# A change to a kernel

A Trainium2 kernel in Tile for eight cores. Each change is traced through the code before it is run; then its result is given, and at the end why.

## The inputs

From the reference program:

~~~python
kernel_name = 'mk_xattn_ffn_d1_seqx_r8_46d296'
~~~

The reference program's inputs, by name, type and shape, before any split over the cores:

~~~text
x: bfloat16 [4, 256, 128]
ctx_1024: bfloat16 [4, 1601, 128]
L0_xattn_Wq: bfloat16 [128, 128]
L0_xattn_bq: bfloat16 [128]
L0_xattn_Wk: bfloat16 [128, 128]
L0_xattn_bk: bfloat16 [128]
L0_xattn_Wv: bfloat16 [128, 128]
L0_xattn_bv: bfloat16 [128]
L0_ffn_router_weight: bfloat16 [8, 128]
L0_ffn_router_bias: bfloat16 [8]
L0_ffn_gate_up_proj: bfloat16 [8, 128, 512]
L0_ffn_gate_up_bias: bfloat16 [8, 512]
L0_ffn_down_proj: bfloat16 [8, 256, 128]
L0_ffn_down_bias: bfloat16 [8, 128]
~~~

## The kernel

This version passes the check below.

~~~python
import math
import concourse.bass as bass
from concourse import mybir
from concourse.masks import make_identity
from concourse.replica_groups import get_cc_xor_peer_info
BF = mybir.dt.bfloat16
F32 = mybir.dt.float32
ALU = mybir.AluOpType
ACT = mybir.ActivationFunctionType
AX = mybir.AxisListType
ET = mybir.EngineType
P = 128
NK = 1601
NB = 13
TAIL = NK - 12 * P
NA = 6
WA = NA * P
WB = NK - WA
E = 8
SCALE = 1.0 / (128.0 ** 0.5)
ALPHA = 1.702
LIMIT = 7.0
CAP = LIMIT / (1.0 + math.exp(-ALPHA * LIMIT))
def input_shard_spec():
    return {
        "x": (("core_a", "core_b"), "hbm", None),
        "ctx_1024": (("core_a", "core_b"), None, None),
    }
def perm(ap):
    return ap.rearrange("p (q t) -> p t q", t=2)
def kernel(tc, ins, outs):
    nc = tc.nc
    ins = {k: v.ap() if hasattr(v, "ap") and callable(v.ap) else v[:] for k, v in ins.items()}
    out = outs[0][:]
    out_v = out.rearrange("b (q t) d -> q b (t d)", t=2)
    with (
        tc.sbuf_pool(name="sb", bufs=1) as sb,
        tc.tile_pool(name="wk", bufs=2) as wk,
        tc.psum_pool(name="pa", bufs=1) as pa,
    ):
        every = sb.tile([P, 4, 2, P], BF, name="every")
        mine = sb.tile([P, P], BF, name="mine")
        engines = {ET.PE, ET.Activation, ET.DVE, ET.Pool, ET.SP}
        with tc.manual_schedule(engines=engines):
            t = loads(tc, nc, ins, sb, every)
        with tc.collective(
            replica_groups=[list(range(8))], shared_outs=[every[:]], sems=1
        ) as cc:
            (recv,) = cc.sems
            with tc.manual_schedule(engines=engines):
                body(tc, nc, t, sb, wk, pa, mine)
            for arm in tc.SwitchCoreId([ET.Pool], n=128):
                rank = arm.logical % 8
                base = arm.logical - rank
                if rank == 0:
                    inc = 2 * sum(
                        bin(get_cc_xor_peer_info(base + r, r).peer_dma_mask).count("1")
                        for r in range(1, 8)
                    )
                    cc.wait_entry_barrier(synchronizes=[every[:]])
                    for t in range(2):
                        nc.gpsimd.tensor_copy(
                            every[0:64, 0, t, :], mine[64 * t : 64 * t + 64, :]
                        )
                    cc.wait_inc(recv, inc, acquire=[every[:]])
                else:
                    info = get_cc_xor_peer_info(arm.logical, rank)
                    b, h = rank // 2, rank % 2
                    for t in range(2):
                        cc.remote_dma(
                            every[64 * h : 64 * h + 64, b, t, :],
                            mine[64 * t : 64 * t + 64, :],
                            remote_sem=recv,
                            pid=info.peer_pid,
                            routing_id=info.peer_routing_id,
                            dma_engine_mask=info.peer_dma_mask,
                        )
            nc.sync.dma_start(out=out_v, in_=every[:].rearrange("p b t d -> p b (t d)"))
class T:
    pass
def loads(tc, nc, ins, sb, every):
    t = T()
    def mk(name, shape, dt=BF):
        x = sb.tile(list(shape), dt, name=name)
        setattr(t, name, x)
        return x
    xt = mk("xt", (P, P))
    xp = mk("xp", (P, P))
    wq = mk("wq", (P, P))
    wkk = mk("wkk", (P, P))
    wv = mk("wv", (P, P))
    cx = [mk(f"cx{i}", (P, 4, P)) for i in range(3)]
    cxt = mk("cxt", (P, P))
    bk = mk("bk", (P, 1))
    bq = mk("bq", (P, 1))
    bvb = mk("bvb", (P, P))
    rw = mk("rw", (8, P))
    rbb = mk("rbb", (P, 8))
    gu = mk("gu", (P, E, 512))
    gub = mk("gub", (P, 256))
    dn = mk("dn", (P, E, 2, P))
    dnb = mk("dnb", (E, P))
    ident = mk("ident", (P, P))
    ctx = ins["ctx_1024"][0]
    cv = ctx[0 : 12 * P, :].rearrange("(p j) d -> p j d", j=12)
    xv = ins["x"][0].rearrange("(p t) d -> t p d", t=2)
    nc.gpsimd.dma_start(out=wkk[:], in_=ins["L0_xattn_Wk"])
    nc.sync.dma_start(out=xt[:], in_=ins["x"][0])
    nc.scalar.dma_start(out=wq[:], in_=ins["L0_xattn_Wq"])
    nc.scalar.preload_act_table_set("natural_log_exp_and_others")
    for i in range(3):
        nc.sync.dma_start(out=cx[i][:], in_=cv[:, 4 * i : 4 * i + 4, :])
    nc.sync.dma_start(out=cxt[0:TAIL, :], in_=ctx[12 * P : NK, :])
    nc.sync.dma_start(out=wv[:], in_=ins["L0_xattn_Wv"])
    zero = mk("zero", (P, 512))
    nc.vector.memset(zero[:], 0.0)
    nc.vector.memset(ident[:], 0.0)
    nc.vector.memset(every[:], 0.0)
    nc.vector.memset(gub[:], 0.0)
    nc.vector.memset(gub[32:33, :], 1.0)
    epst = mk("epst", (P, 1), F32)
    nc.vector.memset(epst[:], 1e-5)
    vv = mk("vv", (P, NB, P + 1))
    nc.vector.memset(vv[:, :, P : P + 1], 1.0)
    ecst = mk("ecst", (P, E), F32)
    nc.vector.memset(ecst[:], 2.718281828459045)
    sel8 = mk("sel8", (P, 8), F32)
    nc.vector.memset(sel8[:], 3.0e38)
    nc.gpsimd.affine_select(
        out=ident[:],
        in_=ident[:],
        compare_op=ALU.not_equal,
        fill=1.0,
        base=0,
        pattern=[[-1, P]],
        channel_multiplier=1,
    )
    with nc.allow_non_contiguous_dma(reason="bias columns"):
        nc.gpsimd.dma_start(out=bq[:], in_=ins["L0_xattn_bq"].rearrange("(p o) -> p o", o=1))
        nc.gpsimd.dma_start(out=bk[:], in_=ins["L0_xattn_bk"].rearrange("(p o) -> p o", o=1))
    nc.gpsimd.dma_start(
        out=bvb[:],
        in_=ins["L0_xattn_bv"].rearrange("(o d) -> o d", o=1).to_broadcast([P, P]),
    )
    nc.gpsimd.dma_start(
        out=rbb[:],
        in_=ins["L0_ffn_router_bias"].rearrange("(o d) -> o d", o=1).to_broadcast([P, 8]),
    )
    nc.sync.dma_start(out=xp[0:64, :], in_=xv[0])
    nc.sync.dma_start(out=xp[64:128, :], in_=xv[1])
    nc.sync.dma_start(out=rw[:], in_=ins["L0_ffn_router_weight"])
    nc.sync.dma_start(
        out=gub[0:16, :], in_=ins["L0_ffn_gate_up_bias"].rearrange("e (s n) -> (e s) n", n=256)
    )
    nc.sync.dma_start(out=dnb[:], in_=ins["L0_ffn_down_bias"])
    nc.sync.dma_start(out=gu[:], in_=ins["L0_ffn_gate_up_proj"].rearrange("e h n -> h e n"))
    nc.sync.dma_start(
        out=dn[:],
        in_=ins["L0_ffn_down_proj"].rearrange("e (i c) h -> i e c h", c=2),
    )
    mk("pid", (P, P))
    mk("sel", (P, 16))
    return t
def ln_stats(nc, wk, epst, xin, between=lambda: None):
    st = wk.tile([P, 6], F32, name="st")
    mv = wk.tile([P, 2], F32, name="mv")
    rs = wk.tile([P, 1], F32, name="rs")
    nc.vector.bn_stats(out=st[:], in_=xin)
    nc.vector.bn_aggr(out=mv[:], in_=st[:])
    nc.scalar.activation(rs[:], mv[:, 1:2], ACT.Ln, bias=epst)
    between()
    nc.scalar.activation(rs[:], rs[:], ACT.Exp, scale=-0.5)
    return mv, rs
def body(tc, nc, t, sb, wk, pa, mine):
    z, el, rl, rwT = attention(tc, nc, t, sb, wk, pa)
    experts(tc, nc, t, sb, wk, pa, mine, z, el, rl, rwT)
def bank(pool, name, dt=F32, shape=(P, 512), tag="a", bufs=3):
    return pool.tile(list(shape), dt, name=name, tag=tag, bufs=bufs)
def attention(tc, nc, t, sb, wk, pa):
    ident = t.ident
    vv, cx, zero = t.vv, (t.cx0, t.cx1, t.cx2), t.zero
    def col(name):
        return sb.tile([P, 1], F32, name=name)
    def warm(dst, n, w=P):
        for _ in range(n):
            nc.tensor.matmul(dst[:, 0:w], lhsT=zero[:, 0:P], rhs=zero[:, 0:w], start=True, stop=True)
    rwT = sb.tile([P, 8], BF, name="rwT")
    with tc.psum_pool(name="ps", bufs=1) as ps:
        dmy = ps.tile([P, 1024], F32, name="dmy", tag="s", bufs=2)
        warm(dmy, 5, 512)
        wq_ps = bank(pa, "wq_ps", BF)
        wk_ps = bank(pa, "wk_ps", BF)
        nc.tensor.transpose(wq_ps[:, 0:P], t.wq[:], ident[:])
        nc.tensor.transpose(wk_ps[:, 0:P], t.wkk[:], ident[:])
        wqT = sb.tile([P, P], BF, name="wqT")
        wkT = sb.tile([P, P], BF, name="wkT")
        mv1, rs1 = ln_stats(
            nc, wk, t.epst[:], t.xt[:], lambda: nc.scalar.copy(wqT[:], wq_ps[:, 0:P])
        )
        nc.scalar.copy(wkT[:], wk_ps[:, 0:P])
        xn = sb.tile([P, P], BF, name="xn")
        nc.vector.tensor_scalar(xn[:], t.xt[:], mv1[:, 0:1], rs1[:], ALU.subtract, ALU.mult)
        warm(dmy, 3)
        m_ps = bank(pa, "m_ps")
        nc.tensor.matmul(m_ps[:, 0:P], lhsT=wqT[:], rhs=wkT[:], start=True, stop=True)
        mg = sb.tile([P, P], BF, name="mg")
        nc.scalar.mul(mg[:], m_ps[:, 0:P], SCALE)
        xn_ps = bank(pa, "xn_ps", BF)
        nc.tensor.transpose(xn_ps[:, 0:P], xn[:], ident[:])
        pid = t.pid
        nc.vector.tensor_copy(pid[:].rearrange("p (t q) -> p t q", t=2), perm(ident[:]))
        xnT = sb.tile([P, P], BF, name="xnT")
        nc.vector.tensor_copy(xnT[:], xn_ps[:, 0:P])
        nc.tensor.matmul(dmy[:, 512:513], lhsT=wkT[:], rhs=t.bq[:], start=True, stop=True)
        b2 = col("b2")
        nc.scalar.mul(b2[:], dmy[:, 512:513], SCALE)
        cxT = sb.tile([P, NK], BF, name="cxT")
        t_ps = {}
        def ctx_T(i):
            tt = bank(pa, f"t_ps{i}", BF, (P, 1024))
            t_ps[i] = tt
            for j in range(4):
                nc.tensor.transpose(tt[:, j * P : (j + 1) * P], cx[i][:, j, :], ident[:])
            if i == 2:
                nc.tensor.transpose(
                    tt[:, 512 : 512 + TAIL], t.cxt[0:TAIL, :], ident[0:TAIL, 0:TAIL]
                )
        def ctx_E(eng, i):
            w = 512 if i < 2 else 512 + TAIL
            eng(cxT[:, 512 * i : 512 * i + w], t_ps[i][:, 0:w])
        ctx_T(0)
        ctx_E(nc.scalar.copy, 0)
        q_ps = bank(pa, "q_ps", tag="o", bufs=1)
        nc.tensor.matmul(q_ps[:, 0:P], lhsT=mg[:], rhs=xnT[:], start=True, stop=True)
        qT = sb.tile([P, P], BF, name="qT")
        nc.vector.tensor_scalar(qT[:], q_ps[:, 0:P], b2[:], None, ALU.add)
        ctx_T(1)
        ctx_E(nc.vector.tensor_copy, 1)
        nc.tensor.matmul(dmy[:, 513:514], lhsT=wqT[:], rhs=t.bk[:], start=True, stop=True)
        g = sb.tile([P, 1], BF, name="g")
        nc.scalar.mul(g[:], dmy[:, 513:514], SCALE)
        bqs = sb.tile([P, 1], BF, name="bqs")
        nc.scalar.mul(bqs[:], t.bq[:], SCALE)
        s_a = ps.tile([P, 1024], F32, name="s_a", tag="s", bufs=2)
        s_b = ps.tile([P, 1024], F32, name="s_b", tag="s", bufs=2)
        def score(tt, o, lo, hi):
            nc.tensor.matmul(
                tt[:, o : o + hi - lo], lhsT=qT[:], rhs=cxT[:, lo:hi], start=True, stop=True
            )
        def v_block(i):
            v_ps = bank(pa, f"v_ps{i}", F32, (P, 4, P))
            m = 4 if i < 3 else 1
            n = P if i < 3 else TAIL
            for j in range(m):
                k = 4 * i + j
                nc.tensor.matmul(
                    v_ps[0:n, j, :],
                    lhsT=cxT[:, k * P : k * P + n],
                    rhs=t.wv[:],
                    start=True,
                    stop=True,
                )
            return lambda: nc.scalar.copy(vv[0:n, 4 * i : 4 * i + m, 0:P], v_ps[0:n, 0:m, :])
        score(s_a, 0, 0, 512)
        ctx_T(2)
        ctx_E(nc.vector.tensor_copy, 2)
        score(s_a, 512, 512, WA)
        nc.tensor.matmul(q_ps[:, 256:257], lhsT=xnT[:], rhs=g[:], start=True, stop=False)
        nc.tensor.matmul(
            q_ps[:, 256:257], lhsT=bqs[:].to_broadcast([P, P]), rhs=t.bk[:], start=False, stop=True
        )
        v_block(0)()
        score(s_b, 0, WA, WA + 512)
        score(s_b, 512, WA + 512, NK)
        cp, cm = col("cp"), col("cm")
        nc.vector.tensor_scalar(cp[:], q_ps[:, 256:257], 100.0, None, ALU.add)
        nc.vector.tensor_scalar(cm[:], q_ps[:, 256:257], -100.0, None, ALU.add)
        v_block(1)()
        nmA, negA = col("nmA"), col("negA")
        nc.vector.tensor_reduce(out=nmA[:], in_=s_a[:, 0:WA], axis=AX.X, op=ALU.max, negate=True)
        nc.vector.tensor_scalar(negA[:], nmA[:], cp[:], cm[:], ALU.min, ALU.max)
        rw_ps = bank(pa, "rw_ps", BF)
        nc.tensor.transpose(rw_ps[:, 0:8], t.rw[:], ident[0:8, 0:8])
        v_ev2 = v_block(2)
        v_ev3 = v_block(3)
        xb = sb.tile([P, P], F32, name="xb")
        nc.gpsimd.tensor_tensor(out=xb[:], in0=t.xp[:], in1=t.bvb[:], op=ALU.add)
        pr = sb.tile([P, NK], BF, name="pr")
        lowA, low, fA = col("lowA"), col("low"), col("fA")
        nc.scalar.copy(rwT[:], rw_ps[:, 0:8])
        nc.scalar.activation(pr[:, 0:512], s_a[:, 0:512], ACT.Exp, bias=negA[:])
        nc.scalar.activation(lowA[:], cp[:], ACT.Exp, bias=negA[:], scale=-1.0)
        nc.scalar.activation(pr[:, 512:WA], s_a[:, 512:WA], ACT.Exp, bias=negA[:])
        v_ev2()
        nmB, nmx, negm = col("nmB"), col("nmx"), col("negm")
        nc.vector.tensor_reduce(out=nmB[:], in_=s_b[:, 0:WB], axis=AX.X, op=ALU.max, negate=True)
        nc.vector.tensor_tensor(nmx[:], nmA[:], nmB[:], ALU.min)
        nc.vector.tensor_scalar(negm[:], nmx[:], cp[:], cm[:], ALU.min, ALU.max)
        pT = sb.tile([P, NB, P], BF, name="pT")
        p_ps = {}
        def clampP(lo, hi, lw):
            nc.vector.tensor_scalar(pr[:, lo:hi], pr[:, lo:hi], 1.0, lw[:], ALU.min, ALU.max)
        def p_T(a, b, idt):
            tt = bank(pa, f"p_ps{a}", BF, (P, 4, P))
            p_ps[a] = tt
            for j in range(a, b):
                n = P if j < 12 else TAIL
                nc.tensor.transpose(tt[0:n, j - a, :], pr[:, j * P : j * P + n], idt[:])
        def p_E(eng, a, b):
            n = TAIL if a == 12 else P
            eng(pT[0:n, a:b, :], p_ps[a][0:n, 0 : b - a, :])
        o_ps = bank(pa, "o_ps", tag="o", bufs=1)
        def o_mm(a, b, off, start):
            for j in range(a, b):
                n = P if j < 12 else TAIL
                nc.tensor.matmul(
                    o_ps[:, off : off + P + 1],
                    lhsT=pT[0:n, j, :],
                    rhs=vv[0:n, j, :],
                    start=(start and j == a),
                    stop=(j == NA - 1 or j == NB - 1),
                )
        clampP(0, 512, lowA)
        p_T(0, 4, ident)
        clampP(512, WA, lowA)
        p_T(4, 6, ident)
        nc.scalar.activation(pr[:, WA : WA + 512], s_b[:, 0:512], ACT.Exp, bias=negm[:])
        nc.scalar.activation(fA[:], negA[:], ACT.Exp, bias=negm[:], scale=-1.0)
        nc.gpsimd.tensor_tensor(out=low[:], in0=lowA[:], in1=fA[:], op=ALU.mult)
        p_E(nc.vector.tensor_copy, 0, 4)
        o_mm(0, 4, 0, True)
        nc.scalar.activation(pr[:, WA + 512 : NK], s_b[:, 512:WB], ACT.Exp, bias=negm[:])
        p_E(nc.scalar.copy, 4, 6)
        v_ev3()
        o_mm(4, 6, 0, False)
        clampP(WA, WA + 512, low)
        p_T(6, 10, pid)
        clampP(WA + 512, NK, low)
        dfA = sb.tile([P, P], BF, name="dfA")
        nc.vector.tensor_scalar(dfA[:], pid[:], fA[:], None, ALU.mult)
        p_T(12, 13, pid)
        p_T(10, 12, pid)
        oa = sb.tile([P, P + 1], BF, name="oa")
        nc.scalar.copy(oa[:], o_ps[:, 0 : P + 1])
        p_E(nc.scalar.copy, 12, 13)
        p_E(nc.vector.tensor_copy, 6, 10)
        p_E(nc.scalar.copy, 10, 12)
        nc.tensor.matmul(
            o_ps[:, 256 : 256 + P + 1], lhsT=dfA[:], rhs=oa[:], start=True, stop=False
        )
        o_mm(6, 10, 256, False)
        for j in (12, 10, 11):
            n = P if j < 12 else TAIL
            nc.tensor.matmul(
                o_ps[:, 256 : 256 + P + 1],
                lhsT=pT[0:n, j, :],
                rhs=vv[0:n, j, :],
                start=False,
                stop=(j == 11),
            )
        z = sb.tile([P, P], F32, name="z")
        el = col("el")
        l_ps = o_ps[:, 256 + P : 257 + P]
        nc.vector.scalar_tensor_tensor(
            z[:], xb[:], l_ps, o_ps[:, 256 : 256 + P], ALU.mult, ALU.add
        )
        rl = col("rl")
        nc.vector.tensor_scalar(el[:], l_ps, l_ps, 1e-5, ALU.mult, ALU.mult)
        nc.vector.reciprocal(rl[:], l_ps)
    return z, el, rl, rwT
def experts(tc, nc, t, sb, wk, pa, mine, z, el, rl, rwT):
    ident, gu, gub, dn, dnb, sel = t.ident, t.gu, t.gub, t.dn, t.dnb, t.sel
    nc.gpsimd.tensor_copy(sel[:], ident[:, 0:16])
    nc.gpsimd.memset(sel[32:33, :].rearrange("p (e s) -> p e s", s=2)[:, :, 1:2], 1.0)
    mv2, rs2 = ln_stats(nc, wk, el[:], z[:])
    x2 = sb.tile([P, P], F32, name="x2")
    nc.gpsimd.tensor_tensor(out=x2[:], in0=z[:], in1=rl[:].to_broadcast([P, P]), op=ALU.mult)
    nc.scalar.preload_act_table_set("silu_and_others")
    hn = sb.tile([P, P], BF, name="hn")
    nc.vector.tensor_scalar(hn[:], z[:], mv2[:, 0:1], rs2[:], ALU.subtract, ALU.mult)
    with tc.psum_pool(name="pm", bufs=1, reuse_waits="tile") as pm:
        G, U = {}, {}
        def gu_bias(g):
            G[g] = pm.tile([P, 2, 2, P], F32, name="G", tag="G", bufs=2)
            U[g] = pm.tile([P, 2, 2, P], F32, name="U", tag="U", bufs=2)
            for half, gt in ((0, G[g]), (1, U[g])):
                for c in range(2):
                    nc.tensor.matmul(
                        gt[:, :, c, :],
                        lhsT=gub[:].rearrange("p (i c) -> p c i", c=2)[:, c, :],
                        rhs=sel[:]
                        .rearrange("p (e s) -> p s e", s=2)[:, half, 2 * g : 2 * g + 2]
                        .unsqueeze(2)
                        .to_broadcast([P, 2, P]),
                        start=(c == 0),
                        stop=False,
                        skip_group_check=True,
                    )
        def gu_mm(g, half):
            gt = (G, U)[half][g]
            for k in range(2):
                w = gu[:, 2 * g + k, 256 * half : 256 * half + 256].rearrange(
                    "p (i c) -> p c i", c=2
                )
                for c in range(2):
                    nc.tensor.matmul(
                        gt[:, k, c, :],
                        lhsT=w[:, c, :],
                        rhs=hT[:],
                        start=False,
                        stop=(k == 1 and c == 1),
                        skip_group_check=True,
                    )
        acc_ps = bank(pa, "acc_ps", tag="o", bufs=1)
        hT_ps = bank(pa, "hT_ps", BF)
        gu_bias(0)
        gu_bias(1)
        nc.tensor.transpose(hT_ps[:, 0:P], hn[:], ident[:])
        hT = sb.tile([P, P], BF, name="hT")
        nc.vector.tensor_copy(hT[:], hT_ps[:, 0:P])
        lg_ps = bank(pa, "lg_ps")
        gu_mm(0, 0)
        nc.tensor.matmul(lg_ps[:, 0:8], lhsT=hT[:], rhs=rwT[:], start=True, stop=True)
        gu_mm(0, 1)
        gu_mm(1, 0)
        gu_mm(1, 1)
        wr = sb.tile([P, 8], F32, name="wr")
        wrb = sb.tile([P, 8], BF, name="wrb")
        lg = sb.tile([P, 8], F32, name="lg")
        top = sb.tile([P, 8], F32, name="top")
        mk = sb.tile([P, 8], F32, name="mk")
        zz = sb.tile([P, 8], F32, name="zz")
        ez = sb.tile([P, 8], F32, name="ez")
        ezm = sb.tile([P, 8], F32, name="ezm")
        se = sb.tile([P, 1], F32, name="se")
        rse = sb.tile([P, 1], F32, name="rse")
        def router_a():
            nc.vector.tensor_tensor(lg[:], lg_ps[:, 0:8], t.rbb[:], ALU.add)
            nc.vector.max(top[:], lg[:])
            nc.gpsimd.tensor_tensor(
                out=zz[:], in0=lg[:], in1=top[:, 0:1].to_broadcast([P, 8]), op=ALU.subtract
            )
            nc.gpsimd.tensor_tensor(out=ez[:], in0=t.ecst[:], in1=zz[:], op=ALU.pow)
        def router_m():
            nc.vector.tensor_copy(t.sel8[:, 0:2], top[:, 0:2])
            nc.vector.match_replace(mk[:], t.sel8[:], lg[:], 3.2e38)
        def router_b():
            nc.vector.tensor_reduce(out=se[:], in_=ez[:], axis=AX.X, op=ALU.add)
            nc.vector.scalar_tensor_tensor(ezm[:], mk[:], 3.1e38, ez[:], ALU.is_ge, ALU.mult)
            nc.vector.reciprocal(rse[:], se[:])
            nc.vector.tensor_scalar(wr[:], ezm[:], rse[:], None, ALU.mult)
            nc.gpsimd.tensor_copy(wrb[:], wr[:])
        sg, up, y = {}, {}, {}
        def silu(g):
            sg[g] = wk.tile([P, 2, 2, P], BF, name="sg", bufs=4)
            nc.scalar.activation(sg[g][:], G[g][:], ACT.Silu, scale=ALPHA)
        def upcopy(g):
            up[g] = wk.tile([P, 2, 2, P], BF, name="up", bufs=4)
            nc.scalar.copy(up[g][:], U[g][:])
        def upclip(g):
            src = up.get(g)
            if src is None:
                up[g] = wk.tile([P, 2, 2, P], BF, name="up", bufs=4)
                src = U[g]
            nc.vector.tensor_scalar(up[g][:], src[:], LIMIT + 1, 1 - LIMIT, ALU.min, ALU.max)
        def glu(g):
            nc.vector.tensor_scalar(sg[g][:], sg[g][:], ALPHA * CAP, 1.0 / ALPHA, ALU.min, ALU.mult)
        def act(g, eng=nc.vector):
            eng.tensor_tensor(out=up[g][:], in0=up[g][:], in1=sg[g][:], op=ALU.mult)
        def down(g, dst=None):
            if dst is None:
                y[g] = bank(pa, f"y{g}", F32, (P, 4, P))
            for k in range(2):
                for c in range(2):
                    nc.tensor.matmul(
                        y[g][:, k, :] if dst is None else dst,
                        lhsT=up[g][:, k, c, :],
                        rhs=dn[:, 2 * g + k, c, :],
                        start=(c == 0 and dst is None),
                        stop=(c == 1 and (dst is None or k == 1)),
                        skip_group_check=dst is not None,
                    )
        yw = sb.tile([P, 6, P], BF, name="yw")
        def scale_y(e):
            nc.scalar.mul(yw[:, e, :], y[e // 2][:, e % 2, :], wr[:, e : e + 1])
        def add_y(e):
            nc.tensor.matmul(
                acc_ps[:, 0:P],
                lhsT=ident[:],
                rhs=yw[:, e, :],
                start=False,
                stop=False,
                skip_group_check=True,
            )
        wb = sb.tile([P, 2, P], BF, name="wb")
        wT = sb.tile([8, P], BF, name="wT")
        def spread():
            w_ps = bank(pa, "w_ps", F32, (P, 4, P))
            for k in range(2):
                nc.tensor.matmul(
                    w_ps[:, k, :],
                    lhsT=wrb[:, 6 + k : 7 + k].to_broadcast([P, P]),
                    rhs=ident[:],
                    start=True,
                    stop=True,
                )
            nc.tensor.matmul(w_ps[0:8, 2, :], lhsT=wrb[:], rhs=ident[:], start=True, stop=True)
            nc.scalar.copy(wb[:], w_ps[:, 0:2, :])
            nc.scalar.copy(wT[:], w_ps[0:8, 2, :])
            nc.tensor.matmul(
                acc_ps[:, 0:P],
                lhsT=wT[:],
                rhs=dnb[:],
                start=True,
                stop=False,
                skip_group_check=True,
            )
        silu(0)
        router_a()
        upclip(0)
        silu(1)
        upcopy(1)
        glu(0)
        act(0)
        gu_bias(2)
        gu_mm(2, 0)
        gu_mm(2, 1)
        router_m()
        silu(2)
        glu(1)
        upclip(1)
        act(1)
        down(0)
        gu_bias(3)
        gu_mm(3, 0)
        gu_mm(3, 1)
        silu(3)
        router_b()
        upcopy(3)
        down(1)
        upclip(2)
        spread()
        glu(2)
        act(2)
        glu(3)
        for e in range(4):
            scale_y(e)
        nc.vector.tensor_tensor(
            sg[3][:],
            sg[3][:],
            wb[:].unsqueeze(2).to_broadcast([P, 2, 2, P]),
            ALU.mult,
        )
        down(2)
        upclip(3)
        for e in range(4):
            add_y(e)
        act(3)
        for e in range(4, 6):
            scale_y(e)
        for e in range(4, 6):
            add_y(e)
        down(3, acc_ps[:, 0:P])
        nc.vector.tensor_tensor(mine[:], acc_ps[:, 0:P], x2[:], ALU.add)
~~~

## The check

Each version is built for the chip and then run in the instruction-level simulator with its race detector on. The run must end, and the outputs must be finite and agree with the reference within bounds. A version can fail by a data race, a semaphore race, a deadlock, NaN or inf, wrong values, a read of memory that it has not written, or a refusal by the build. The simulator fills memory that was never written with NaN and refuses most reads of bytes that still belong to an earlier tile. Tile gives a tile its slot at its first write; tiles of one tag take their slots in the order in which the code first writes them, while other ready work may be reordered; a deadlock over slots is found when the kernel is built. The race detector takes semaphore waits and drains, with what follows from them, as order. Queue order serves between TensorE's matmuls and transposes, except in the row-tile case below; on another engine it does not order a compute instruction's write after an earlier compute instruction's read, whatever the distance. It also counts as data races, when nothing orders them, two engines on one PSUM bank and 32-partition quadrant, reads included; two matmuls from different row tiles of one tiling mode into one bank and quadrant; and two Pool instructions in which different Q7 cores both read or both write the same 16 partitions, the cores being counted from each operand's start partition. A wait on an engine's compute instruction covers its earlier compute instructions. Most reads of SBUF or PSUM bytes last written under another tensor's name are refused, padding included.

## Change 1, to the kernel above

~~~diff
--- before.py
+++ after.py
@@ -115,15 +115,12 @@
     zero = mk("zero", (P, 512))
     nc.vector.memset(zero[:], 0.0)
     nc.vector.memset(ident[:], 0.0)
-    nc.vector.memset(every[:], 0.0)
     nc.vector.memset(gub[:], 0.0)
     nc.vector.memset(gub[32:33, :], 1.0)
     epst = mk("epst", (P, 1), F32)
     nc.vector.memset(epst[:], 1e-5)
     vv = mk("vv", (P, NB, P + 1))
     nc.vector.memset(vv[:, :, P : P + 1], 1.0)
-    ecst = mk("ecst", (P, E), F32)
-    nc.vector.memset(ecst[:], 2.718281828459045)
     sel8 = mk("sel8", (P, 8), F32)
     nc.vector.memset(sel8[:], 3.0e38)
     nc.gpsimd.affine_select(
@@ -146,6 +143,7 @@
         out=rbb[:],
         in_=ins["L0_ffn_router_bias"].rearrange("(o d) -> o d", o=1).to_broadcast([P, 8]),
     )
+    nc.gpsimd.memset(every[:], 0.0)
     nc.sync.dma_start(out=xp[0:64, :], in_=xv[0])
     nc.sync.dma_start(out=xp[64:128, :], in_=xv[1])
     nc.sync.dma_start(out=rw[:], in_=ins["L0_ffn_router_weight"])
@@ -161,19 +159,20 @@
     mk("pid", (P, P))
     mk("sel", (P, 16))
     return t
-def ln_stats(nc, wk, epst, xin, between=lambda: None):
+def ln_stats(nc, wk, epst, xin, between=lambda: None, after_stats=lambda: None):
     st = wk.tile([P, 6], F32, name="st")
     mv = wk.tile([P, 2], F32, name="mv")
     rs = wk.tile([P, 1], F32, name="rs")
     nc.vector.bn_stats(out=st[:], in_=xin)
+    after_stats()
     nc.vector.bn_aggr(out=mv[:], in_=st[:])
     nc.scalar.activation(rs[:], mv[:, 1:2], ACT.Ln, bias=epst)
     between()
     nc.scalar.activation(rs[:], rs[:], ACT.Exp, scale=-0.5)
     return mv, rs
 def body(tc, nc, t, sb, wk, pa, mine):
-    z, el, rl, rwT = attention(tc, nc, t, sb, wk, pa)
-    experts(tc, nc, t, sb, wk, pa, mine, z, el, rl, rwT)
+    z, el, rl, l_ps, rwT = attention(tc, nc, t, sb, wk, pa)
+    experts(tc, nc, t, sb, wk, pa, mine, z, el, rl, l_ps, rwT)
 def bank(pool, name, dt=F32, shape=(P, 512), tag="a", bufs=3):
     return pool.tile(list(shape), dt, name=name, tag=tag, bufs=bufs)
 def attention(tc, nc, t, sb, wk, pa):
@@ -186,6 +185,20 @@
             nc.tensor.matmul(dst[:, 0:w], lhsT=zero[:, 0:P], rhs=zero[:, 0:w], start=True, stop=True)
     rwT = sb.tile([P, 8], BF, name="rwT")
     with tc.psum_pool(name="ps", bufs=1) as ps:
+        cxT = sb.tile([P, NK], BF, name="cxT")
+        t_ps = {}
+        def ctx_T(i):
+            tt = bank(pa, f"t_ps{i}", BF, (P, 1024))
+            t_ps[i] = tt
+            for j in range(4):
+                nc.tensor.transpose(tt[:, j * P : (j + 1) * P], cx[i][:, j, :], ident[:])
+            if i == 2:
+                nc.tensor.transpose(
+                    tt[:, 512 : 512 + TAIL], t.cxt[0:TAIL, :], ident[0:TAIL, 0:TAIL]
+                )
+        def ctx_E(eng, i):
+            w = 512 if i < 2 else 512 + TAIL
+            eng(cxT[:, 512 * i : 512 * i + w], t_ps[i][:, 0:w])
         dmy = ps.tile([P, 1024], F32, name="dmy", tag="s", bufs=2)
         warm(dmy, 5, 512)
         wq_ps = bank(pa, "wq_ps", BF)
@@ -200,7 +213,8 @@
         nc.scalar.copy(wkT[:], wk_ps[:, 0:P])
         xn = sb.tile([P, P], BF, name="xn")
         nc.vector.tensor_scalar(xn[:], t.xt[:], mv1[:, 0:1], rs1[:], ALU.subtract, ALU.mult)
-        warm(dmy, 3)
+        warm(dmy, 2)
+        ctx_T(0)
         m_ps = bank(pa, "m_ps")
         nc.tensor.matmul(m_ps[:, 0:P], lhsT=wqT[:], rhs=wkT[:], start=True, stop=True)
         mg = sb.tile([P, P], BF, name="mg")
@@ -214,27 +228,12 @@
         nc.tensor.matmul(dmy[:, 512:513], lhsT=wkT[:], rhs=t.bq[:], start=True, stop=True)
         b2 = col("b2")
         nc.scalar.mul(b2[:], dmy[:, 512:513], SCALE)
-        cxT = sb.tile([P, NK], BF, name="cxT")
-        t_ps = {}
-        def ctx_T(i):
-            tt = bank(pa, f"t_ps{i}", BF, (P, 1024))
-            t_ps[i] = tt
-            for j in range(4):
-                nc.tensor.transpose(tt[:, j * P : (j + 1) * P], cx[i][:, j, :], ident[:])
-            if i == 2:
-                nc.tensor.transpose(
-                    tt[:, 512 : 512 + TAIL], t.cxt[0:TAIL, :], ident[0:TAIL, 0:TAIL]
-                )
-        def ctx_E(eng, i):
-            w = 512 if i < 2 else 512 + TAIL
-            eng(cxT[:, 512 * i : 512 * i + w], t_ps[i][:, 0:w])
-        ctx_T(0)
         ctx_E(nc.scalar.copy, 0)
+        ctx_T(1)
         q_ps = bank(pa, "q_ps", tag="o", bufs=1)
         nc.tensor.matmul(q_ps[:, 0:P], lhsT=mg[:], rhs=xnT[:], start=True, stop=True)
         qT = sb.tile([P, P], BF, name="qT")
         nc.vector.tensor_scalar(qT[:], q_ps[:, 0:P], b2[:], None, ALU.add)
-        ctx_T(1)
         ctx_E(nc.vector.tensor_copy, 1)
         nc.tensor.matmul(dmy[:, 513:514], lhsT=wqT[:], rhs=t.bk[:], start=True, stop=True)
         g = sb.tile([P, 1], BF, name="g")
@@ -279,19 +278,19 @@
         nmA, negA = col("nmA"), col("negA")
         nc.vector.tensor_reduce(out=nmA[:], in_=s_a[:, 0:WA], axis=AX.X, op=ALU.max, negate=True)
         nc.vector.tensor_scalar(negA[:], nmA[:], cp[:], cm[:], ALU.min, ALU.max)
-        rw_ps = bank(pa, "rw_ps", BF)
-        nc.tensor.transpose(rw_ps[:, 0:8], t.rw[:], ident[0:8, 0:8])
+        v_block(3)()
+        nc.tensor.matmul(
+            q_ps[:, 400:408], lhsT=t.rw[:], rhs=ident[0:8, 0:8], start=True, stop=True
+        )
+        nc.scalar.copy(rwT[:], q_ps[:, 400:408])
         v_ev2 = v_block(2)
-        v_ev3 = v_block(3)
         xb = sb.tile([P, P], F32, name="xb")
         nc.gpsimd.tensor_tensor(out=xb[:], in0=t.xp[:], in1=t.bvb[:], op=ALU.add)
         pr = sb.tile([P, NK], BF, name="pr")
         lowA, low, fA = col("lowA"), col("low"), col("fA")
-        nc.scalar.copy(rwT[:], rw_ps[:, 0:8])
         nc.scalar.activation(pr[:, 0:512], s_a[:, 0:512], ACT.Exp, bias=negA[:])
         nc.scalar.activation(lowA[:], cp[:], ACT.Exp, bias=negA[:], scale=-1.0)
         nc.scalar.activation(pr[:, 512:WA], s_a[:, 512:WA], ACT.Exp, bias=negA[:])
-        v_ev2()
         nmB, nmx, negm = col("nmB"), col("nmx"), col("negm")
         nc.vector.tensor_reduce(out=nmB[:], in_=s_b[:, 0:WB], axis=AX.X, op=ALU.max, negate=True)
         nc.vector.tensor_tensor(nmx[:], nmA[:], nmB[:], ALU.min)
@@ -320,20 +319,25 @@
                     start=(start and j == a),
                     stop=(j == NA - 1 or j == NB - 1),
                 )
+        def fill(n, w=P):
+            warm(o_ps[:, 256:384], n, w)
         clampP(0, 512, lowA)
+        fill(10)
         p_T(0, 4, ident)
         clampP(512, WA, lowA)
         p_T(4, 6, ident)
+        nc.scalar.activation(fA[:], negA[:], ACT.Exp, bias=negm[:], scale=-1.0)
         nc.scalar.activation(pr[:, WA : WA + 512], s_b[:, 0:512], ACT.Exp, bias=negm[:])
-        nc.scalar.activation(fA[:], negA[:], ACT.Exp, bias=negm[:], scale=-1.0)
         nc.gpsimd.tensor_tensor(out=low[:], in0=lowA[:], in1=fA[:], op=ALU.mult)
         p_E(nc.vector.tensor_copy, 0, 4)
+        fill(4)
         o_mm(0, 4, 0, True)
         nc.scalar.activation(pr[:, WA + 512 : NK], s_b[:, 512:WB], ACT.Exp, bias=negm[:])
         p_E(nc.scalar.copy, 4, 6)
-        v_ev3()
+        v_ev2()
         o_mm(4, 6, 0, False)
         clampP(WA, WA + 512, low)
+        fill(2)
         p_T(6, 10, pid)
         clampP(WA + 512, NK, low)
         dfA = sb.tile([P, P], BF, name="dfA")
@@ -345,6 +349,7 @@
         p_E(nc.scalar.copy, 12, 13)
         p_E(nc.vector.tensor_copy, 6, 10)
         p_E(nc.scalar.copy, 10, 12)
+        fill(3)
         nc.tensor.matmul(
             o_ps[:, 256 : 256 + P + 1], lhsT=dfA[:], rhs=oa[:], start=True, stop=False
         )
@@ -366,13 +371,12 @@
         )
         rl = col("rl")
         nc.vector.tensor_scalar(el[:], l_ps, l_ps, 1e-5, ALU.mult, ALU.mult)
-        nc.vector.reciprocal(rl[:], l_ps)
-    return z, el, rl, rwT
-def experts(tc, nc, t, sb, wk, pa, mine, z, el, rl, rwT):
+    return z, el, rl, l_ps, rwT
+def experts(tc, nc, t, sb, wk, pa, mine, z, el, rl, l_ps, rwT):
     ident, gu, gub, dn, dnb, sel = t.ident, t.gu, t.gub, t.dn, t.dnb, t.sel
     nc.gpsimd.tensor_copy(sel[:], ident[:, 0:16])
     nc.gpsimd.memset(sel[32:33, :].rearrange("p (e s) -> p e s", s=2)[:, :, 1:2], 1.0)
-    mv2, rs2 = ln_stats(nc, wk, el[:], z[:])
+    mv2, rs2 = ln_stats(nc, wk, el[:], z[:], after_stats=lambda: nc.vector.reciprocal(rl[:], l_ps))
     x2 = sb.tile([P, P], F32, name="x2")
     nc.gpsimd.tensor_tensor(out=x2[:], in0=z[:], in1=rl[:].to_broadcast([P, P]), op=ALU.mult)
     nc.scalar.preload_act_table_set("silu_and_others")
@@ -415,12 +419,16 @@
         hT_ps = bank(pa, "hT_ps", BF)
         gu_bias(0)
         gu_bias(1)
+        for _ in range(8):
+            nc.tensor.matmul(
+                acc_ps[:, 384:512], lhsT=t.zero[:, 0:P], rhs=t.zero[:, 0:P], start=True, stop=True
+            )
         nc.tensor.transpose(hT_ps[:, 0:P], hn[:], ident[:])
         hT = sb.tile([P, P], BF, name="hT")
         nc.vector.tensor_copy(hT[:], hT_ps[:, 0:P])
         lg_ps = bank(pa, "lg_ps")
+        nc.tensor.matmul(lg_ps[:, 0:8], lhsT=hT[:], rhs=rwT[:], start=True, stop=True)
         gu_mm(0, 0)
-        nc.tensor.matmul(lg_ps[:, 0:8], lhsT=hT[:], rhs=rwT[:], start=True, stop=True)
         gu_mm(0, 1)
         gu_mm(1, 0)
         gu_mm(1, 1)
@@ -434,20 +442,29 @@
         ezm = sb.tile([P, 8], F32, name="ezm")
         se = sb.tile([P, 1], F32, name="se")
         rse = sb.tile([P, 1], F32, name="rse")
+        th = sb.tile([P, 8], F32, name="th")
+        om = sb.tile([P, 8], F32, name="om")
+        rom = sb.tile([P, 8], F32, name="rom")
         def router_a():
             nc.vector.tensor_tensor(lg[:], lg_ps[:, 0:8], t.rbb[:], ALU.add)
             nc.vector.max(top[:], lg[:])
-            nc.gpsimd.tensor_tensor(
-                out=zz[:], in0=lg[:], in1=top[:, 0:1].to_broadcast([P, 8]), op=ALU.subtract
-            )
-            nc.gpsimd.tensor_tensor(out=ez[:], in0=t.ecst[:], in1=zz[:], op=ALU.pow)
+            nc.vector.tensor_scalar(zz[:], lg[:], top[:, 0:1], None, ALU.subtract)
+            nc.vector.tensor_copy(t.sel8[:, 0:2], top[:, 0:2])
         def router_m():
-            nc.vector.tensor_copy(t.sel8[:, 0:2], top[:, 0:2])
             nc.vector.match_replace(mk[:], t.sel8[:], lg[:], 3.2e38)
-        def router_b():
+        def router_t():
+            nc.scalar.activation(th[:], zz[:], ACT.Tanh, scale=0.5)
+        def router_e():
+            nc.vector.tensor_scalar(om[:], th[:], -1.0, 1.0, ALU.mult, ALU.add)
+            router_m()
+            nc.vector.reciprocal(rom[:], om[:])
+        def router_f():
+            nc.vector.scalar_tensor_tensor(ez[:], th[:], 1.0, rom[:], ALU.add, ALU.mult)
+        def router_g():
             nc.vector.tensor_reduce(out=se[:], in_=ez[:], axis=AX.X, op=ALU.add)
             nc.vector.scalar_tensor_tensor(ezm[:], mk[:], 3.1e38, ez[:], ALU.is_ge, ALU.mult)
             nc.vector.reciprocal(rse[:], se[:])
+        def router_h():
             nc.vector.tensor_scalar(wr[:], ezm[:], rse[:], None, ALU.mult)
             nc.gpsimd.tensor_copy(wrb[:], wr[:])
         sg, up, y = {}, {}, {}
@@ -517,42 +534,47 @@
             )
         silu(0)
         router_a()
+        router_t()
         upclip(0)
         silu(1)
+        router_e()
         upcopy(1)
         glu(0)
+        router_f()
         act(0)
+        router_g()
         gu_bias(2)
         gu_mm(2, 0)
         gu_mm(2, 1)
-        router_m()
         silu(2)
         glu(1)
+        router_h()
         upclip(1)
         act(1)
         down(0)
         gu_bias(3)
         gu_mm(3, 0)
         gu_mm(3, 1)
+        scale_y(0)
+        scale_y(1)
         silu(3)
-        router_b()
         upcopy(3)
+        upclip(2)
+        glu(2)
+        spread()
         down(1)
-        upclip(2)
-        spread()
-        glu(2)
         act(2)
         glu(3)
-        for e in range(4):
-            scale_y(e)
+        scale_y(2)
+        scale_y(3)
+        upclip(3)
+        down(2)
         nc.vector.tensor_tensor(
             sg[3][:],
             sg[3][:],
             wb[:].unsqueeze(2).to_broadcast([P, 2, 2, P]),
             ALU.mult,
         )
-        down(2)
-        upclip(3)
         for e in range(4):
             add_y(e)
         act(3)
~~~

### Trace

1. The diff, in order:
- `loads`: the DVE memset of `every` becomes a Pool memset; `ecst` goes.
- `ln_stats` gains `after_stats`; `l_ps` is passed to `experts`.
- `ctx_T`/`ctx_E` are defined earlier; `ctx_T(0)` runs before `m_ps`, `ctx_T(1)` before `q_ps`; `warm(dmy, 2)`.
- `v_block(3)` is evacuated at once, `v_ev2` later; the router transpose becomes a matmul into `q_ps[:, 400:408]`.
- `fill` writes zeros to `o_ps[:, 256:384]` 10, 4, 2 and 3 times; `fA` moves up.
- The reciprocal of `l_ps` moves behind `bn_stats`; eight zero matmuls go to `acc_ps[:, 384:512]`; the `lg_ps` matmul moves up.
- The router uses Tanh instead of Pool pow, split into pieces; `th`, `om`, `rom` are new; the expert tail is reordered.

2. `nc.gpsimd.memset(every[:], 0.0)`. Could a remote write land before it? It is traced in `loads`, ahead of `tc.collective(... shared_outs=[every[:]])`, and rank 0 has `cc.wait_entry_barrier(synchronizes=[every[:]])`. The readiness of `every` depends on its tracked accessors, now a Pool writer in place of a DVE one. Rank 0's later Pool copies write `every[0:64, ...]` from start partition 0, as the memset does, so cores 0 to 3 write partitions 0-63 in both. No core mismatch arises between these writes. The operand is SBUF, legal for Pool.

3. Tag "a", three slots, first writes in order: wq, wk, t0, m, xn, t1, t2, v0, v1, v3, v2, p0, p4, p6, p12, p10. Does one need a tile released only later in the code?
- t0 takes the third slot. m takes wq's: the `wqT` copy is inside `ln_stats`, earlier. xn takes wk's, copied to `wkT` earlier.
- t1 finds a free slot: m is read by the `mg` multiply, xn by the `xnT` copy and t0 by `ctx_E(nc.scalar.copy, 0)`, just before `ctx_T(1)`. t2, v0 and v1 find free slots too: the tiles before each of them are already read.
- v3 takes t2's, read by `ctx_E(..., 2)`; v2 takes v0's, copied by `v_block(0)()`.
- p0 takes v1's and p4 takes v3's, which `v_block(3)()` frees at once. Here v2, p0 and p4 are live: exactly three.
- p6, p12 and p10 find slots: `p_E` of 0-4 and 4-6 and `v_ev2()` all precede `p_T(6, 10, pid)`.
No cycle closes.

4. Are `vv` blocks written before use? Block 2 (k = 8..11) is first read in `o_mm(6, 10, ...)`, after `v_ev2()`. Block 3 is k = 12, 65 partitions, copied earlier; it reads `cxT[:, 1536:1601]`, which `ctx_E` 2 wrote as 1024 + 577. Complete.

5. The router weight: `lhsT=t.rw[:]` is [8, 128], `rhs=ident[0:8, 0:8]`, so the output is [128, 8] = rw transposed, exact in fp32. Columns 400:408 lie in the 512-column bank. Its `start=True` clears the bank's bits; is a sum open there? The group at column 256 has already had `stop=True`, and the Trainium skill's PSUM page says that only bits are cleared, not data, so `cp` and `cm` keep their value. DVE readers and the PE writer share the bank inside one tensor, which Tile serializes. The only readers of `q_ps` are `qT`, `cp`, `cm` and the `rwT` copy, all before `o_ps`'s first write.

6. `fill` uses `start=True` in the bank of the attention sums. Could it wipe a running sum? `fill(4)` precedes `o_mm(0, 4, 0, True)`. Between that call and `o_mm(4, 6, 0, False)` stand only an Exp, `p_E` and `v_ev2`; no fill. j = 5 sets stop. `fill(2)` then clears bits but leaves columns 0:129 intact, and nothing adds to them again before `oa` reads them. `fill(3)` comes before the `dfA` matmul with `start=True`, so columns 256:385 are overwritten, the zeros included; the `o_mm(6, 10, 256, False)` and j = 12, 10, 11 sums follow with no fill inside. The order `oa` copy against `fill(3)` is a same-tensor, same-bank pair between ACT and PE, which Tile serializes. The slice `dst[:, 0:128]` of the 128-column AP is in range.

7. The moved reciprocal reads `l_ps`, column 384 of `o_ps`, after `ps` closes. `o_ps` belongs to `pa`, still open. `acc_ps`, the next tile of tag "o", is first written by the eight zero matmuls, traced after `ln_stats`; the release of `o_ps` waits for z, el and rl, none of which depends on `acc_ps`. `x2` reads `rl` after it is written.

8. The zeros in `acc_ps[:, 384:512]` come before `spread`, whose matmul uses `start=True` on 0:128. Only then follow `add_y` and `down(3, ...)`. The bits are correct, and nothing reads 384:512.

9. Router values: th = tanh(z/2) with z ≤ 0, so om = 1 - th lies in [1, 2] and its reciprocal is finite. (1 + th)/(1 - th) equals e^z; at z = 0 it is 1, so `se` is at least about 1. For very negative z the cancellation costs about 1e-7 absolute, negligible. If Tanh is not in the active set, the skill's ScalarE page says that a compiler pass places a load. `sel8[:, 0:2]` is filled before `router_m`, called within `router_e`; `mk` is ready before `router_g`; `ecst` has no remaining reader. All operands are SBUF fp32.

10. Expert order. `gu_bias(2)` needs G0 and U0: `silu(0)` and `upclip(0)` are earlier. `gu_bias(3)` needs G1 and U1: `silu(1)` and `upcopy(1)` are earlier. `wr` is written by `router_h` before `scale_y(0)`. Tag "a": hT, lg, y0, w, y1, y2; w takes hT's slot, y1 takes lg's, y2 takes y0's, released by `scale_y(0)` and `scale_y(1)`. `upclip(2)` finds no `up[2]` and reads U2, after `gu_mm(2, 1)`. `act(2)` precedes `down(2)`. `wb` is copied in `spread` before the product on `sg[3]`, which comes after `glu(3)` and before `act(3)`. `add_y(0..3)` follow their scales and the start in `spread`.

11. Does the in-order ACT queue block? It runs silu 0, tanh, silu 1, upcopy 1, silu 2, scale 0 and 1, silu 3. scale 0 needs `down(0)`, which needs `act(0)`; all are earlier in code order, so every wait points backwards.

12. No fault was found. The riskiest additions are the `start=True` fills in the attention bank; they close because `o_mm(4, 6, 0, False)` has ended the first sum before `fill(2)`, and the second sum starts after `fill(3)`. The slot count at v2, p0 and p4 is tight but closes by `v_block(3)()`. The forecast is a pass.

Verdict before the run: it passes the check (chance of passing: 88 in 100).

### Result

The version passed the check.

## Why change 1 passed

A near version deadlocked:

~~~text
concourse.bass_interp.DeadlockException: Deadlock detected!
Tile p_ps0_304 (needed by I-305, InstMatmult from kernel.py::305) is waiting for a slot of tag 'a' of pool 'pa' (bufs=3); all of that tag's slots are held by rw_ps_267, v_ps2_269, v_ps3_274.
If the tiles on a line above must be live at the same time, raise bufs= for their tag or give some of them another tag.
Core 0, ins I-306, InstMatmult from kernel.py::305 deadlocked waiting for instruction I-305, InstMatmult from kernel.py::305 to start in instruction I-306
Core 0, ins I-307, InstMatmult from kernel.py::305 deadlocked waiting for instruction I-305, InstMatmult from kernel.py::305 to start in instruction I-307
[cut]
~~~

From that version to this one:

~~~diff
--- before.py
+++ after.py
@@ -279,8 +279,10 @@
         nc.vector.tensor_reduce(out=nmA[:], in_=s_a[:, 0:WA], axis=AX.X, op=ALU.max, negate=True)
         nc.vector.tensor_scalar(negA[:], nmA[:], cp[:], cm[:], ALU.min, ALU.max)
-        rw_ps = bank(pa, "rw_ps", BF)
-        nc.tensor.transpose(rw_ps[:, 0:8], t.rw[:], ident[0:8, 0:8])
+        v_block(3)()
+        nc.tensor.matmul(
+            q_ps[:, 400:408], lhsT=t.rw[:], rhs=ident[0:8, 0:8], start=True, stop=True
+        )
+        nc.scalar.copy(rwT[:], q_ps[:, 400:408])
         v_ev2 = v_block(2)
-        v_ev3 = v_block(3)
         xb = sb.tile([P, P], F32, name="xb")
         nc.gpsimd.tensor_tensor(out=xb[:], in0=t.xp[:], in1=t.bvb[:], op=ALU.add)
@@ -319,5 +321,5 @@
                 )
         def fill(n, w=P):
-            warm(o_ps[:, 392:512], n, min(w, 120))
+            warm(o_ps[:, 256:384], n, w)
         clampP(0, 512, lowA)
         fill(10)
@@ -331,10 +333,7 @@
         fill(4)
         o_mm(0, 4, 0, True)
-        fill(4)
         nc.scalar.activation(pr[:, WA + 512 : NK], s_b[:, 512:WB], ACT.Exp, bias=negm[:])
         p_E(nc.scalar.copy, 4, 6)
         v_ev2()
-        v_ev3()
-        nc.scalar.copy(rwT[:], rw_ps[:, 0:8])
         o_mm(4, 6, 0, False)
         clampP(WA, WA + 512, low)
~~~

Tag `a` has bufs=3, and tiles take slots in first-write order. The place most likely to break is the first write of `p_ps0` in `p_T(0, 4, ident)`.

In the near version `rw_ps`, `v_ps2` and `v_ps3` were written just before it. Their only readers, `v_ev2()`, `v_ev3()` and `nc.scalar.copy(rwT[:], rw_ps[:, 0:8])`, stood after `p_T(0, 4, ident)`. They also stood behind `p_E(nc.scalar.copy, 4, 6)`, which reads the transposes that follow `p_ps0`. The message names exactly these three holders and `p_ps0` as the waiter. That the ACT copies were stuck behind `p_E` is likely; the message does not show it.

In this version `v_block(3)()` copies its tile at once, and the router weight goes to `q_ps[:, 400:408]` under tag `o`. Only `v_ps2` outlives `p_T`'s start, so `p_ps0` and `p_ps4` find slots, and `v_ev2()` precedes `p_T(6, 10, pid)`.

The third hunk also removes a `fill(4)` between `o_mm(0, 4, 0, True)` and `o_mm(4, 6, 0, False)`. The skill's PSUM page says that a start clears the whole bank's written-bits, so the second call would have overwritten the partial sum (not run). The slot rule comes from the section "The check" and the message.

The trace in hindsight. The forecast was right. Step 3 decided it: its slot walk recounts correctly, with `v_ps2`, `p_ps0` and `p_ps4` as the three live tiles, and it credits `v_block(3)()`. Step 6 rightly finds no fill inside an open sum.

Step 9 has one false sentence, "All operands are SBUF fp32". `router_a` reads `lg_ps[:, 0:8]` in PSUM and `t.rbb`, which is bf16, and `wrb` is bf16. VectorE may read one PSUM tensor, so nothing changes.

The pass settles in the simulator the doubts on the `every` memset, the moved reciprocal and the Tanh router; it settles nothing about the chip.

To carry over. When copies out of a PSUM tag are delayed or tiles reordered, list the tiles of that tag in first-write order and check that the reader freeing each reused slot does not stand behind work that needs the new tile. When filler matmuls with `start=True` are added, check that none falls inside an open sum in the same bank.
